# A change to a kernel

A Trainium2 kernel in raw Bass. Each change is traced through the code before it is run; then its result is given, and at the end why.

## The inputs

From the reference program:

~~~python
kernel_name = 'mk_adj_ffn_d1_adj_r2_2343b5'
~~~

The reference program's inputs, by name, type and shape:

~~~text
x: float32 [2048, 512]
adj: float32 [2048, 2048]
L0_gnn_W: float32 [8, 512, 64]
L0_gnn_a1: float32 [8, 64]
L0_gnn_a2: float32 [8, 64]
L0_gnn_W1: float32 [256, 512]
L0_gnn_b1: float32 [256]
L0_gnn_W2: float32 [128, 256]
L0_gnn_b2: float32 [128]
L0_gnn_W3: float32 [256, 128]
L0_gnn_b3: float32 [256]
L0_gnn_W4: float32 [512, 256]
L0_gnn_b4: float32 [512]
L0_ffn_gate_W: float32 [512, 8]
L0_ffn_gate_b: float32 [8]
L0_ffn_expert_W: float32 [8, 512, 512]
L0_ffn_expert_b: float32 [8, 512]
~~~

## The kernel

This version passes the check below. Parts that the changes do not touch are left out, as marked.

~~~python
from contextlib import ExitStack
import concourse.bass as bass
from concourse import mybir
ALU = mybir.AluOpType
ACT = mybir.ActivationFunctionType
AX = mybir.AxisListType
F32 = mybir.dt.float32
F32R = mybir.dt.float32r
BF16 = mybir.dt.bfloat16
RMAX = bass.bass_isa.ReduceOp.max
P = 128
N = 2048
F = 512
H = 8
D = 64
DX = D + 1
NT = N // P
KF = F // P
CH = 512
NC = N // CH
TC = CH // P
E = 8
# ... lines 23 to 30 left out
TOPK = 2
NS = (TOPK * N + E * (P - 1)) // P
XR = 3
STEEP = float(2 ** 64)
def layer_kernel(nc, x, adj_t, w, a1, a2, w1, b1, w2, b2, w3, b3, w4, b4,
                 gate_w, gate_b, expert_w, expert_b, ident, head_pick, before, route, prefix, out):
    with ExitStack() as whole:
        def sb(stack, name, shape, dt=F32, side=None):
            return stack.enter_context(nc.sbuf_tensor(name, shape, dt, side=side))
        def ps(stack, name, shape, dt=F32):
            return stack.enter_context(nc.psum_tensor(name, shape, dt))
        def sem(name):
            return whole.enter_context(nc.semaphore(name))
        id_sb = sb(whole, "id_sb", [P, P])
# ... lines 45 to 50 left out
        num = sb(sums_kept, "num", [P, NT, H, DX], side="right")
# ... lines 52 to 60 left out
        with ExitStack() as st:
            xs = sb(st, "xs", [P, NT, F])
            xt_hi = sb(st, "xt_hi", [P, 2, KF, CH], F32R)
            xt_lo = sb(st, "xt_lo", [P, 2, KF, CH], F32R)
# ... lines 65 to 93 left out
            wh_done, wh_out, rows_done, rows_out = sem("wh_done"), sem("wh_out"), sem("rows_done"), sem("rows_out")
            ones_done = sem("ones_done")
            with nc.Block() as block:
# ... lines 97 to 112 left out
                def _(pool):
# ... lines 114 to 118 left out
                    def deviation(k):
                        mine = rstd[:, k * TC:(k + 1) * TC]
# ... lines 121 to 137 left out
                def _(dve):
# ... lines 139 to 153 left out
                    def cut_lo(k):
                        for f in range(KF):
                            dve.wait_ge(xhi_done, k * KF + f + 1)
                            dve.tensor_tensor(xt_lo[:, k % 2, f, :], p_x[:, f, :], xt_hi[:, k % 2, f, :].bitcast(F32),
                                              ALU.subtract).then_inc(xlo_done, 1)
# ... lines 159 to 233 left out
                def _(pe):
                    pe.wait_ge(id_in, 16)
                    def turn(k):
                        for u in range(TC):
                            pe.wait_ge(xn_done, k * TC + u + 1)
                            for f in range(KF):
                                mm = pe.transpose(p_x[:, f, u * P:(u + 1) * P],
                                                  xn[:, u, f * P:(f + 1) * P], id_sb[:])
                                if u == TC - 1:
                                    mm.then_inc(xt_done, 1)
                    def wh(k, tiles):
                        for u in tiles:
                            if k * TC + u >= 2:
                                pe.wait_ge(wh_out, k * TC + u - 1)
                            for f in range(KF):
                                hi, lo = (t[:, k % 2, f, u * P:(u + 1) * P] for t in (xt_hi, xt_lo))
                                pe.matmul(p_wh[:, u % 2, :], hi, w_hi[:, f, :], start=(f == 0), stop=False)
                                pe.matmul(p_wh[:, u % 2, :], hi, w_lo[:, f, :], start=False, stop=False)
                                mm = pe.matmul(p_wh[:, u % 2, :], lo, w_hi[:, f, :], start=False, stop=(f == KF - 1))
                            mm.then_inc(wh_done, 1)
                    def logits(k):
                        if k:
                            pe.wait_ge(rows_out, k)
                        for n, (l, r) in enumerate([(wa_hi, xt_hi), (wa_hi, xt_lo), (wa_lo, xt_hi)]):
                            for f in range(KF):
                                mm = pe.matmul(p_rows[:], l[:, f, :], r[:, k % 2, f, :], start=(n + f == 0), stop=(n == 2 and f == KF - 1))
# ... lines 260 to 272 left out
        with ExitStack() as st:
# ... lines 274 to 302 left out
            with nc.Block() as block:
# ... lines 304 to 310 left out
                def _(pe):
                    for t in range(NT):
                        mm = pe.transpose(p_sd[:, t, :], rows[:, t * P:(t + 1) * P], id_sb[0:2 * H, 0:2 * H])
                    mm.then_inc(sd_done, 1)
                    pe.wait_ge(ones_s, 1)
                    for t in range(NT):
                        mm = pe.matmul(p_cs[:], ones[:], num[:, t, :, 0:D], start=(t == 0), stop=(t == NT - 1))
# ... lines 318 to 381 left out
        RB = 2
        HT = NG * TC
        with ExitStack() as st:
# ... lines 385 to 397 left out
            DXX = 2 * PARTS * DX
            def heads(eng, body):
# ... lines 400 to 404 left out
            with nc.Block() as block:
                @block.sync
                def _(sp):
                    for c in range(1, NC):
                        with sp.Fori(0, NT // 2) as j:
                            sp.wait_ge(conv_done, (c - 1) * (NT // 2) + 1 + j)
                            sp.dma_start(adj_in[:], adj_tiles[:, bass.ds(j * 2, 2), c * CH:(c + 1) * CH]).then_inc(adj_in_s, 16)
                @block.gpsimd
                def _(pool):
                    pool.sem_inc(conv_done, 1)
                    pool.sem_inc(sums_used, 3)
                    def scale_head(n, c, h, hb):
                        pool.wait_ge(acc_read, TC * n + 2 * TC)
                        pool.tensor_tensor(sums[:, hb], sums[:, hb],
                                           scale[:, c * TC:(c + 1) * TC, h, :].unsqueeze(3).broadcast_to([P, TC, 2, DX]),
                                           ALU.mult).then_inc(scaled, 1)
                        mine = num[:, c * TC:(c + 1) * TC, h, :]
                        pool.wait_ge(scaled, 4 * n + 1)
                        pool.tensor_tensor(mine, sums[:, hb, :, 0, :], sums[:, hb, :, 1, :], ALU.add).then_inc(sums_used, 1)
                        pool.wait_ge(sums_used, n + 4)
                        pool.tensor_scalar(empty[:], num[:, c * TC:(c + 1) * TC, h, D], 0.0, None, ALU.is_equal).then_inc(scaled, 1)
                        pool.wait_ge(scaled, 4 * n + 2)
                        pool.tensor_tensor(mean[:], colsum[:, h:h + 1, :].broadcast_to([P, TC, DX]),
                                           empty[:].unsqueeze(2).broadcast_to([P, TC, DX]), ALU.mult).then_inc(scaled, 1)
                        pool.wait_ge(scaled, 4 * n + 3)
                        pool.tensor_tensor(mine, mine, mean[:], ALU.add).then_inc(scaled, 1)
# ... lines 431 to 440 left out
                def _(act):
                    act.sem_inc(relu_done, 2 * NG * JG)
                    def body(n, c, h, hb, cb):
                        act.wait_ge(s_ready, n + 1)
                        for g in range(NG):
                            act.wait_ge(m1_used, n * NG + g + 1)
                            act.wait_ge(m0_ready, n * NG + g + 1)
                            for j in range(JG):
                                t = g * JG + j
                                act.activation(m1[:, g, j, :], p_s[:, hb, :], ACT.Relu, scale=STEEP,
                                               bias=steep_d[:, t, bass.ds(h, 1)]).then_inc(relu_done, 1)
                    heads(act, body)
                @block.vector
                def _(dve):
                    dve.sem_inc(m0_ready, NG)
                    dve.memset(fill[:], 0.0).then_inc(fill_s, 1)
                    def evacuate(n, hb):
                        dve.wait_ge(sums_used, n + 1)
                        for i in range(TC):
                            dve.wait_ge(tiles_done, n * HT + TC + i + 1)
                            dve.tensor_reduce(sums[:, 1 - hb, i], p_acc[:, i, 0:DXX].rearrange("p (m k d) -> p m d k", m=2, k=PARTS),
                                              AX.X, ALU.add).then_inc(acc_read, 1)
                    def body(n, c, h, hb, cb):
                        dve.wait_ge(conv_done, c * (NT // 2) + 1)
                        for g in range(NG):
                            edges = adj_bf[:, cb, g * JG:(g + 1) * JG, :]
                            dve.wait_ge(relu_done, (n * NG + g) * JG + (2 * NG + 1) * JG)
                            dve.tensor_tensor(m1[:, g], m1[:, g], edges, ALU.min).then_inc(m1_ready, 1)
                            dve.wait_ge(tiles_done, (n * NG + g) * TC + TC)
                            dve.wait_ge(m1_ready, n * NG + g + 1)
                            dve.tensor_tensor(m0[:, g % RB], edges, m1[:, g], ALU.subtract).then_inc(m0_ready, 1)
                            if g == 0:
                                evacuate(n, hb)
# ... lines 474 to 476 left out
                def _(pe):
# ... lines 478 to 483 left out
                    def body(n, c, h, hb, cb):
                        for g in range(NG):
                            if g == 1:
                                pe.wait_ge(relu_done, n * NG * JG + 2 * NG * JG)
                                pe.matmul(p_s[:, 1 - hb, :], pick[:, bass.ds(h + 1, 1), :].rearrange("p a c -> p (a c)"),
                                          s_rows3[:, bass.ds(c * CH, CH)], start=True, stop=True).then_inc(s_ready, 1)
                            pe.wait_ge(m1_ready, n * NG + g + 1)
                            for i in range(TC):
                                if g == 0:
                                    pe.wait_ge(acc_read, n * TC + i + 1)
                                for j in range(JG):
                                    mm = pe.matmul(p_acc[:, i, 0:DXX // 2], m1[:, g, j, i * P:(i + 1) * P],
                                                   uv[:, g * JG + j, bass.ds(h, 1), 0].rearrange("p a k d -> p (a k d)"),
                                                   start=(g == 0 and j == 0), stop=False, skip_group_check=True)
                            mm.then_inc(m1_used, 1)
                            pe.wait_ge(m0_ready, n * NG + g + 1 + NG)
                            for i in range(TC):
                                for j in range(JG):
                                    mm = pe.matmul(p_acc[:, i, DXX // 2:DXX], m0[:, g % RB, j, i * P:(i + 1) * P],
                                                   uv[:, g * JG + j, bass.ds(h, 1), 1].rearrange("p a k d -> p (a k d)"),
                                                   start=False, stop=(g == NG - 1 and j == JG - 1), skip_group_check=True)
                                mm.then_inc(tiles_done, 1)
# ... lines 506 to 508 left out
        x2 = sb(late, "x2", [P, NT, F])
        scores = sb(late, "scores", [P, NT, E])
        route_sb = sb(late, "route_sb", [P, P + NS + 1 + NT + 1])
# ... lines 512 to 515 left out
        ew_raw = sb(raw_kept, "ew_raw", [P, E, KF, F])
        ew_in, small_in, xn2_out = sem("ew_in"), sem("small_in"), sem("xn2_out")
        with ExitStack() as st:
            layers = [("w1", w1, F, F1), ("w2", w2, F1, F2), ("w3", w3, F2, F3), ("w4", w4, F3, F), ("gate", gate_w, F, E)]
            cut = {}
            for name, src, k, m_ in layers:
# ... lines 522 to 532 stand in the diff
            stats = sb(st, "stats2", [P, TC, 6])
            mv = sb(st, "mv2", [P, TC, 2])
            rstd = sb(st, "rstd2", [P, TC])
            half = sb(st, "half2", [P, TC])
            eps = sb(st, "eps2", [P, TC])
            p_t = ps(st, "p_t", [P, KF, CH])
            p_m = ps(st, "p_m", [P, 4, CH])
            raw_in = [sem(f"raw_in{i}") for i in range(5)]
# ... lines 541 to 547 stand in the diff
                sem("xb_s"), sem("x2_s"), sem("stat_s"), sem("mean_s"), sem("var_s"), sem("rstd_s"))
            xn2_s, turned2, n_hi, n_lo, g_done, g_out = (
                sem("xn2_s"), sem("turned2"), sem("n_hi"), sem("n_lo"), sem("g_done"), sem("g_out"))
            raw, at = {}, 0
            flat = x2[:].rearrange("p t f -> p (t f)")
            for name, src, k, m_ in layers:
                raw[name] = flat[:, at:at + k // P * m_].rearrange("p (k m) -> p k m", m=m_)
                at += k // P * m_
            def spare(c):
                return num[:, c * TC:(c + 1) * TC].rearrange("p t h d -> p (t h d)")[:, 0:TC * F].rearrange("p (t f) -> p t f", f=F)
            def steps(stage_parts):
                for k in range(-1, NC + 2):
                    for lag, part in stage_parts:
                        if 0 <= k - lag < NC:
                            part(k - lag)
# ... lines 563 to 571 stand in the diff
                def _(sp):
                    for i, (name, src, k, m_) in enumerate(layers):
                        sp.dma_start(raw[name], src.rearrange("(k p) m -> p k m", p=P)).then_inc(raw_in[i], 16)
                    for dst, src in ((b1_sb, b1), (b2_sb, b2), (b3_sb, b3)):
# ... lines 576 to 588 left out
                    steps([(0, load), (2, store_norm)])
                @block.gpsimd
                def _(pool):
                    pool.memset(half[:], -0.5).then_inc(half_s, 1)
                    pool.memset(eps[:], LN_EPS).then_inc(half_s, 1)
                    pool.wait_ge(half_s, 2)
# ... lines 595 to 603 stand in the diff
                        pool.wait_ge(xb_in[c], 16)
                        pool.tensor_tensor(spare(c), spare(c), b4_sb[:].unsqueeze(1).broadcast_to([P, TC, F]), ALU.add).then_inc(xb_s, 1)
                    def deviation(c):
                        pool.wait_ge(mean_s, TC * (c + 1))
# ... lines 608 to 614 stand in the diff
                        if c:
                            dve.wait_ge(h_out, c)
                        dve.reciprocal(rden[:], num[:, c * TC:(c + 1) * TC, :, D]).then_inc(rden_s, 1)
                        if c == 0:
                            heads_out(dve, c)
                    def negative(c):
# ... lines 621 to 636 stand in the diff
                            dve.tensor_tensor(et_lo[:, f, :], p_t[:, f, :], et_hi[:, f, :].bitcast(F32), ALU.subtract).then_inc(e_lo, 1)
                    def hidden_lo(c, first, slots):
                        for n, slot in enumerate(slots, first):
                            dve.wait_ge(y_act, c * 10 + 2 * n + 2)
                            dve.tensor_tensor(y_lo[:, slot, :], y_f[:, slot, :], y_hi[:, slot, :].bitcast(F32), ALU.subtract).then_inc(y_cut, 1)
                    def layer_out(c):
                        dve.wait_ge(xb_s, c + 1)
                        for i in range(TC):
                            dve.wait_ge(mm_done, c * 9 + 6 + i)
                            dve.tensor_tensor(x2[:, c * TC + i, :], p_m[:, i, :], spare(c)[:, i, :], ALU.add).then_inc(x2_s, 1)
# ... lines 647 to 651 left out
                    def norm(c):
                        dve.wait_ge(rstd_s, c + 1)
                        for i in range(TC):
                            dve.tensor_scalar(spare(c)[:, i, :], x2[:, c * TC + i, :], mv[:, i, 0:1], rstd[:, i:i + 1],
                                              ALU.subtract, ALU.mult).then_inc(xn2_s, 1)
                    def norm_lo(c):
# ... lines 658 to 666 stand in the diff
                        if c == 0:
                            for i, (name, src, k, m_) in enumerate(layers):
                                act.wait_ge(raw_in[i], 16)
                                act.activation(cut[name][0][:], raw[name], ACT.Copy).then_inc(raw_hi, 1)
                            act.wait_ge(b_in, 64)
# ... lines 672 to 677 stand in the diff
                            act.activation(et_hi[:, f, :], p_t[:, f, :], ACT.Copy).then_inc(e_hi, 1)
                    hidden = [(0, b1_sb[:, 0:1], 0), (1, b1_sb[:, 1:2], 1), (2, b2_sb[:, 0:1], 0),
                              (0, b3_sb[:, 0:1], 0), (1, b3_sb[:, 1:2], 1)]
                    def relu(c, which):
                        for n in which:
                            bank, bias, slot = hidden[n]
                            act.wait_ge(mm_done, c * 9 + (5 if n == 3 else n + 1))
                            act.activation(y_f[:, slot, :], p_m[:, bank, :], ACT.Relu, bias=bias).then_inc(y_act, 1)
                            act.activation(y_hi[:, slot, :], p_m[:, bank, :], ACT.Relu, bias=bias).then_inc(y_act, 1)
                    def norm_hi(c):
# ... lines 688 to 699 stand in the diff
                        w_h, w_l = cut[name]
                        for n, (l, r) in enumerate([(w_h, hi), (w_l, hi), (w_h, lo)]):
                            for f in range(k):
                                mm = pe.matmul(dst, l[:, f, o * P:(o + 1) * P], r[:, f, :], start=(n + f == 0), stop=(n == 2 and f == k - 1))
                        return mm
                    def turn(src, done):
                        for f in range(KF):
                            for i in range(TC):
                                mm = pe.transpose(p_t[:, f, i * P:(i + 1) * P], src[:, i, f * P:(f + 1) * P], id_sb[:])
                            mm.then_inc(done, 1)
                    def turn_enc(c):
# ... lines 711 to 717 stand in the diff
                        pe.wait_ge(e_lo, (c + 1) * KF)
                        if c:
                            pe.wait_ge(x2_s, c * TC - 2)
                        for o in range(F1 // P):
                            product(p_m[:, o, :], "w1", o, KF, et_hi, et_lo).then_inc(mm_done, 1)
                    def layer2(c):
# ... lines 724 to 726 left out
                        product(p_m[:, 2, :], "w2", 0, 2, y_hi, y_lo).then_inc(mm_done, 1)
                    def layer3(c):
                        pe.wait_ge(y_cut, c * 5 + 3)
                        for o in range(F3 // P):
                            product(p_m[:, o, :], "w3", o, 1, y_hi, y_lo).then_inc(mm_done, 1)
                    def layer4(c):
# ... lines 733 to 735 left out
                        w_h, w_l = cut["w4"]
                        for i in range(TC):
                            for n, (l, r) in enumerate([(y_hi, w_h), (y_hi, w_l), (y_lo, w_h)]):
                                for f in range(2):
                                    mm = pe.matmul(p_m[:, i, :], l[:, f, i * P:(i + 1) * P], r[:, f, :],
                                                   start=(n + f == 0), stop=(n == 2 and f == 1))
                            mm.then_inc(mm_done, 1)
                    def turn_norm(c):
                        pe.wait_ge(xn2_s, (c + 1) * TC)
                        if c + 1 < NC:
                            pe.wait_ge(e_lo, (c + 2) * KF)
                        turn(spare(c), turned2)
# ... lines 748 to 760 stand in the diff
            ew_lo = sb(st, "ew_lo", [P, E, KF, F], F32R)
            ew_hi = sb(st, "ew_hi", [P, E, KF, F], F32R)
            xt_hi = sb(st, "xt_hi2", [P, XR, F], F32R)
# ... lines 764 to 769 stand in the diff
            col = sb(st, "col", [P, 4, NT])
            ahead = sb(st, "ahead", [P, NT + 1, E])
            pos_e = sb(st, "pos_e", [P, NT, E])
            base = sb(st, "base", [P, 2, E])
            pos = sb(st, "pos", [P, 2, NT])
            tile_no = sb(st, "tile_no", [P, 2 * NT])
            wts = sb(st, "wts", [P, 2, NT])
            pos_u = sb(st, "pos_u", [P, 2, NT], mybir.dt.uint32)
            ids = sb(st, "ids", [P, NS], mybir.dt.uint32)
            slot_e = sb(st, "slot_e", [P, NS], mybir.dt.int32)
            p_t = ps(st, "p_t2", [P, XR, F])
            p_y = ps(st, "p_y", [P, XR, F])
            p_r = ps(st, "p_r", [P, F])
            xg, y_ring = ring[:, 0:XR, :], ring[:, XR:2 * XR, :]
            work = ring[:].rearrange("p r f -> p (r f)")
# ... lines 785 to 791 stand in the diff
            cmp_s = cmp.rearrange("p (s e) -> p s e", e=E)
# ... lines 793 to 799 stand in the diff
            tile_t = route_sb[:, P + NS + 1:P + NS + 1 + NT]
            own_p = route_sb[:, P + NS + 1 + NT:P + NS + 2 + NT]
            eb_in, sc_step, ex2_s, ewhi_s, ewlo_s = sem("eb_in"), sem("sc_step"), sem("ex2_s"), sem("ewhi_s"), sem("ewlo_s")
            prefix_done, node_done, q_scaled, ids_done = sem("prefix_done"), sem("node_done"), sem("q_scaled"), sem("ids_done")
            xg_in = [sem(f"xg_in{r}") for r in range(XR)]
            turned3, xthi_s, xtlo_s, y_done, y_s = sem("turned3"), sem("xthi_s"), sem("xtlo_s"), sem("y_done"), sem("y_s")
            y_out = [sem(f"y_out{r}") for r in range(XR)]
            GB = E
            back_in = [sem(f"back_in{i}") for i in range(GB)]
            mixed, out_s = sem("mixed"), sem("out_s")
            AT_SEL, AT_PR, AT_Q, AT_R = 9, 11, 26, 29
            DVE_CUTS = (2, 5, 7)
            def slot_tiles(eng, body):
# ... lines 813 to 817 left out
            with nc.Block() as block:
                @block.sync
                def _(sp):
                    sp.wait_ge(node_done, 1)
                    for e in range(E):
                        sp.dma_start(eb_bc[:, e, :], expert_b[e].partition_broadcast(P)).then_inc(eb_in, 16)
                    def body(s, k, r, last):
                        sp.wait_ge(y_s, s + 1 + XR)
                        sp.dma_start(y_d.rearrange("(s p) f -> s p f", p=P)[bass.ds(s, 1)].rearrange("a p f -> p (a f)"),
                                     y_ring[:, r, :]).then_inc(y_out[r], 16)
# ... lines 828 to 833 left out
                def _(pool):
                    for e in range(E):
                        if e not in DVE_CUTS:
                            pool.wait_ge(ewhi_s, e + 1)
                            pool.tensor_tensor(ew_lo[:, e], ew_raw[:, e], ew_hi[:, e].bitcast(F32), ALU.subtract).then_inc(ewlo_s, 1)
                    pool.wait_ge(xn2_out, 16 * NC)
                    pool.wait_ge(ids_done, 1)
                    for s in range(NS):
                        if s >= XR:
                            pool.wait_ge(turned3, s - XR + 1)
                        pool.indirect_dma_start(xg[:, s % XR, :], None, xn2_d,
                                                bass.IndirectOffsetOnAxis(ap=ids[:, s:s + 1], axis=0)).then_inc(xg_in[s % XR], 16)
                    for r in range(XR):
                        pool.wait_ge(y_out[r], 16 * (NS // XR + 1))
                    for i in range(2 * NT):
                        if i >= GB:
                            pool.wait_ge(mixed, i - GB + 1)
                        pool.indirect_dma_start(back[:, i % GB, :], None, y_d,
                                                bass.IndirectOffsetOnAxis(ap=pos_u[:, i % 2, i // 2:i // 2 + 1], axis=0)).then_inc(back_in[i % GB], 16)
                @block.scalar
                def _(act):
                    act.wait_ge(ew_in, 16 * E)
                    def cut_hi(e):
                        act.activation(ew_hi[:, e], ew_raw[:, e], ACT.Copy).then_inc(ewhi_s, 1)
# ... lines 858 to 865 left out
                    act.activation(one_q[:, :, 0, :], own_q, ACT.Copy, scale=own_p).then_inc(q_scaled, 1)
                    def body(s, k, r, last):
                        act.wait_ge(turned3, s + 1)
                        act.activation(xt_hi[:, r, :], p_t[:, r, :], ACT.Copy).then_inc(xthi_s, 1)
                    slot_tiles(act, body)
                @block.vector
                def _(dve):
                    steps = [0]
                    def step(ins):
                        steps[0] += 1
                        ins.then_inc(sc_step, 1)
                        dve.wait_ge(sc_step, steps[0])
                    def cut_lo(e):
                        dve.wait_ge(ewhi_s, e + 1)
                        dve.tensor_tensor(ew_lo[:, e], ew_raw[:, e], ew_hi[:, e].bitcast(F32), ALU.subtract).then_inc(ewlo_s, 1)
                    for r in range(XR):
# ... lines 882 to 887 stand in the diff
                    own = scores[:].unsqueeze(3).broadcast_to([P, NT, E, E])
                    dve.wait_ge(xn2_out, 16 * NC)
                    step(dve.tensor_tensor(eq, other, own, ALU.is_equal))
                    tri_e = tri[:].rearrange("p (e f) -> p e f", e=E)
                    step(dve.tensor_tensor(eq, eq, tri_e.unsqueeze(1).broadcast_to([P, NT, E, E]), ALU.mult))
                    step(dve.tensor_tensor(gt, other, own, ALU.is_gt))
                    step(dve.tensor_tensor(gt, gt, eq, ALU.add))
# ... lines 895 to 900 stand in the diff
                    step(dve.tensor_tensor(pr[:], scores[:], col[:, 0, :].unsqueeze(2).broadcast_to([P, NT, E]), ALU.subtract))
                    assert steps[0] == AT_PR
                    dve.wait_ge(prefix_done, 1)
                    step(dve.tensor_copy(ahead[:], p_r[:, 0:(NT + 1) * E].rearrange("p (t e) -> p t e", e=E)))
                    step(dve.tensor_tensor(cmp_n, ahead[:, NT, :].unsqueeze(2).broadcast_to([P, E, NT]),
                                           bound[:, 0:NT].unsqueeze(1).broadcast_to([P, E, NT]), ALU.is_gt))
                    step(dve.tensor_reduce(base[:, 0, :], cmp_n, AX.X, ALU.add))
                    step(dve.tensor_tensor(cmp_e, tri_e, base[:, 0:1, :].broadcast_to([P, E, E]), ALU.mult))
                    step(dve.tensor_reduce(base[:, 0, :], cmp_e, AX.X, ALU.add))
                    step(dve.tensor_scalar(base[:, 1, :], base[:, 0, :], float(P), None, ALU.mult))
                    step(dve.tensor_tensor(pos_e[:], ahead[:, 0:NT, :], base[:, 1:2, :].broadcast_to([P, NT, E]), ALU.add))
                    step(dve.tensor_tensor(pos_e[:], pos_e[:], sel[:], ALU.mult))
                    step(dve.tensor_reduce(pos[:, 1, :], pos_e[:], AX.X, ALU.max))
                    step(dve.tensor_reduce(pos[:, 0, :], pos_e[:], AX.X, ALU.add))
                    step(dve.tensor_tensor(pos[:, 0, :], pos[:, 0, :], pos[:, 1, :], ALU.subtract))
                    by_node = pos[:].rearrange("p a t -> p (a t)")
# ... lines 917 to 941 stand in the diff
                    step(dve.tensor_tensor(pr[:], pr[:], col[:, 1, :].unsqueeze(2).broadcast_to([P, NT, E]), ALU.mult))
                    step(dve.scalar_tensor_tensor(pr[:], pr[:], W_THRES, sel[:], ALU.max, ALU.mult))
                    step(dve.tensor_reduce(col[:, 2, :], pr[:], AX.X, ALU.add))
                    step(dve.tensor_scalar(col[:, 2, :], col[:, 2, :], float(TOPK), None, ALU.mult))
                    step(dve.reciprocal(col[:, 3, :], col[:, 2, :]))
                    step(dve.tensor_tensor(pr[:], pr[:], col[:, 3, :].unsqueeze(2).broadcast_to([P, NT, E]), ALU.mult))
                    step(dve.tensor_tensor(pos_e[:], pos_e[:], pos[:, 1, :].unsqueeze(2).broadcast_to([P, NT, E]), ALU.is_equal))
                    step(dve.tensor_tensor(pos_e[:], pr[:], pos_e[:], ALU.mult))
                    step(dve.tensor_tensor(pr[:], pr[:], pos_e[:], ALU.subtract))
                    step(dve.tensor_reduce(wts[:, 1, :], pos_e[:], AX.X, ALU.add))
# ... lines 952 to 969 stand in the diff
                            i = 2 * t + a
                            dve.wait_ge(back_in[i % GB], 16 * (i // GB + 1))
                            if a:
                                dve.wait_ge(mixed, i)
                            dve.scalar_tensor_tensor(x2[:, t, :], back[:, i % GB, :], wts[:, a, t:t + 1], x2[:, t, :],
                                                     ALU.mult, ALU.add).then_inc(mixed, 1)
                @block.tensor
                def _(pe):
# ... lines 978 to 981 left out
                    for t in range(NT):
                        mm = pe.matmul(counts[:, t + 1:, :], prefix_sb[:, 1, :], sel_bf[:, t:t + 1, :].broadcast_to([P, NT - t, E]),
                                       start=False, stop=(t == NT - 1), skip_group_check=True)
                    mm.then_inc(prefix_done, 1)
                    pe.wait_ge(q_scaled, 1)
                    pe.wait_ge(sc_step, AT_R)
                    for i in range(2 * NT):
                        mm = pe.matmul(p_r[:, 256:256 + 2 * NS], one_r[:, i, :], one_q[:, i].rearrange("p a s -> p (a s)"),
                                       start=(i == 0), stop=(i == 2 * NT - 1))
                    mm.then_inc(node_done, 1)
                    def turn(k, r):
                        pe.wait_ge(xg_in[r], k * 16 + 16)
                        for f in range(KF):
                            mm = pe.transpose(p_t[:, r, f * P:(f + 1) * P], xg[:, r, f * P:(f + 1) * P], id_sb[:])
                        mm.then_inc(turned3, 1)
                    def body(s, k, r, last):
                        if not last:
                            turn(k + (r + 1) // XR, (r + 1) % XR)
                        e = pe.value_load(slot_e[0:1, bass.ds(s, 1)], min_val=0, max_val=E - 1)
                        pe.wait_ge(xtlo_s, s + 1)
                        pe.wait_ge(y_s, s + 1)
                        for f in range(KF):
                            hi, lo = xt_hi[:, r, f * P:(f + 1) * P], xt_lo[:, r, f * P:(f + 1) * P]
                            w_h, w_l = (w_[:, bass.ds(e, 1), f, :].rearrange("p a f -> p (a f)") for w_ in (ew_hi, ew_lo))
                            pe.matmul(p_y[:, r, :], hi, w_h, start=(f == 0), stop=False)
                            pe.matmul(p_y[:, r, :], hi, w_l, start=False, stop=False)
                            mm = pe.matmul(p_y[:, r, :], lo, w_h, start=False, stop=(f == KF - 1))
                        mm.then_inc(y_done, 1)
# ... lines 1010 to 1054 left out
~~~

## The check

Each version is built for the chip and then run in the instruction-level simulator with its race detector on. The run must end, and the outputs must be finite and agree with the reference within bounds. A version can fail by a data race, a semaphore race, a deadlock, NaN or inf, wrong values, a read of memory that it has not written, or a refusal by the build. The simulator fills memory that was never written with NaN and refuses most reads of bytes that still belong to an earlier tile.

## Change 1, to the kernel above

~~~diff
--- before.py
+++ after.py
@@ -522,11 +522,12 @@
                 cut[name] = (sb(st, name + "_hi", [P, k // P, m_], F32R), sb(st, name + "_lo", [P, k // P, m_], F32R))
             b1_sb, b2_sb, b3_sb = sb(st, "b1_sb", [P, F1 // P]), sb(st, "b2_sb", [P, F2 // P]), sb(st, "b3_sb", [P, F3 // P])
             b4_sb = sb(st, "b4_sb", [P, F])
-            h_sb = sb(st, "h_sb", [P, TC, F])
+            h_sb = sb(st, "h_sb", [P, 2, TC, F])
             e_sb = sb(st, "e_sb", [P, TC, F])
             et_hi = sb(st, "et_hi", [P, KF, CH], F32R)
             et_lo = sb(st, "et_lo", [P, KF, CH], F32R)
             y_f = sb(st, "y_f", [P, 2, CH])
+            g_rows = y_f[0:E, 1, :]
             y_hi = sb(st, "y_hi", [P, 2, CH], F32R)
             y_lo = sb(st, "y_lo", [P, 2, CH], F32R)
             rden = sb(st, "rden", [P, TC, H])
@@ -541,7 +542,7 @@
             b_in, raw_hi, raw_lo = sem("b_in"), sem("raw_hi"), sem("raw_lo")
             xb_in = [sem(f"xb_in{c}") for c in range(NC)]
             half_s, rden_s, h_out, min_s = sem("half_s"), sem("rden_s"), sem("h_out"), sem("min_s")
-            shifted, exp_s, enc_s = sem("shifted"), sem("exp_s"), sem("enc_s")
+            exp_s, enc_s, gr_out, g_turned = sem("exp_s"), sem("enc_s"), sem("gr_out"), sem("g_turned")
             turned, e_hi, e_lo = sem("turned"), sem("e_hi"), sem("e_lo")
             mm_done, y_act, y_cut = sem("mm_done"), sem("y_act"), sem("y_cut")
             xb_s, x2_s, stat_s, mean_s, var_s, rstd_s = (
@@ -563,9 +564,9 @@
             def heads_out(eng, c):
                 mine = num[:, c * TC:(c + 1) * TC]
                 eng.wait_ge(rden_s, c + 1)
-                if c:
-                    eng.wait_ge(turned, c * KF)
-                eng.tensor_tensor(h_sb[:].rearrange("p t (h d) -> p t h d", h=H), mine[:, :, :, 0:D],
+                if c >= 2:
+                    eng.wait_ge(turned, (c - 1) * KF)
+                eng.tensor_tensor(h_sb[:, c % 2].rearrange("p t (h d) -> p t h d", h=H), mine[:, :, :, 0:D],
                                   rden[:].unsqueeze(3).broadcast_to([P, TC, H, D]), ALU.mult).then_inc(h_out, 1)
             with nc.Block() as block:
                 @block.sync
@@ -595,9 +596,6 @@
                     def heads(c):
                         if c:
                             heads_out(pool, c)
-                    def shift(c):
-                        pool.wait_ge(min_s, c + 1)
-                        pool.tensor_scalar(h_sb[:], h_sb[:], 0.0, -1.0, ALU.max, ALU.add).then_inc(shifted, 1)
                     def residual(c):
                         if c == 0:
                             pool.wait_ge(b_in, 64)
@@ -608,7 +606,7 @@
                         pool.tensor_tensor(rstd[:], mv[:, :, 1], eps[:], ALU.add).then_inc(var_s, 1)
                         pool.wait_ge(var_s, c + 1)
                         pool.tensor_tensor(rstd[:], rstd[:], half[:], ALU.pow).then_inc(rstd_s, 1)
-                    steps([(-1, heads), (1, deviation), (-1, shift), (-1, residual)])
+                    steps([(-1, heads), (0, residual), (1, deviation)])
                 @block.vector
                 def _(dve):
                     def inverse(c):
@@ -621,16 +619,15 @@
                         dve.wait_ge(h_out, c + 1)
                         if c:
                             dve.wait_ge(enc_s, c)
-                        dve.tensor_scalar(e_sb[:], h_sb[:], 0.0, None, ALU.min).then_inc(min_s, 1)
+                        dve.tensor_scalar(e_sb[:], h_sb[:, c % 2], 0.0, None, ALU.min).then_inc(min_s, 1)
                     def cut_weights(c):
                         if c == 0:
                             for i, (name, src, k, m_) in enumerate(layers):
                                 dve.wait_ge(raw_hi, i + 1)
                                 dve.tensor_tensor(cut[name][1][:], raw[name], cut[name][0][:].bitcast(F32), ALU.subtract).then_inc(raw_lo, 1)
                     def elu(c):
-                        dve.wait_ge(exp_s, c + 1)
-                        dve.wait_ge(shifted, c + 1)
-                        dve.tensor_tensor(h_sb[:], h_sb[:], e_sb[:], ALU.add).then_inc(enc_s, 1)
+                        dve.wait_ge(exp_s, 2 * c + 2)
+                        dve.scalar_tensor_tensor(h_sb[:, c % 2], e_sb[:], -1.0, h_sb[:, c % 2], ALU.add, ALU.add).then_inc(enc_s, 1)
                     def enc_lo(c):
                         for f in range(KF):
                             dve.wait_ge(e_hi, c * KF + f + 1)
@@ -658,9 +655,9 @@
                         for f in range(KF):
                             dve.wait_ge(n_hi, c * KF + f + 1)
                             dve.tensor_tensor(et_lo[:, f, :], p_t[:, f, :], et_hi[:, f, :].bitcast(F32), ALU.subtract).then_inc(n_lo, 1)
-                    steps([(2, norm), (1, lambda c: hidden_lo(c, 0, (0, 1))), (2, norm_lo),
+                    steps([(2, norm), (-1, inverse), (1, lambda c: hidden_lo(c, 0, (0, 1))), (2, norm_lo),
                            (1, lambda c: hidden_lo(c, 2, (0,))), (0, elu), (0, cut_weights), (1, lambda c: hidden_lo(c, 3, (0, 1))),
-                           (0, enc_lo), (-1, inverse), (1, layer_out), (-1, negative)])
+                           (0, enc_lo), (-1, negative), (1, layer_out)])
                 @block.scalar
                 def _(act):
                     def cut_weights(c):
@@ -672,6 +669,7 @@
                     def exp(c):
                         act.wait_ge(min_s, c + 1)
                         act.activation(e_sb[:], e_sb[:], ACT.Exp).then_inc(exp_s, 1)
+                        act.activation(h_sb[:, c % 2], h_sb[:, c % 2], ACT.Relu).then_inc(exp_s, 1)
                     def enc_hi(c):
                         for f in range(KF):
                             act.wait_ge(turned, c * KF + f + 1)
@@ -688,12 +686,15 @@
                         for f in range(KF):
                             act.wait_ge(turned2, c * KF + f + 1)
                             act.activation(et_hi[:, f, :], p_t[:, f, :], ACT.Copy).then_inc(n_hi, 1)
+                    def rows_out(c):
+                        act.wait_ge(g_done, c + 1)
+                        act.activation(g_rows, p_m[0:E, 3, :], ACT.Copy).then_inc(gr_out, 1)
                     def scores_out(c):
-                        act.wait_ge(g_done, c + 1)
+                        act.wait_ge(g_turned, c + 1)
                         act.activation(scores[:, c * TC:(c + 1) * TC, :], p_m[:, 3, 0:TC * E].rearrange("p (t e) -> p t e", e=E),
                                        ACT.Copy).then_inc(g_out, 1)
                     steps([(0, cut_weights), (1, lambda c: relu(c, (0, 1))), (2, norm_hi), (1, lambda c: relu(c, (2,))),
-                           (2, scores_out), (1, lambda c: relu(c, (3, 4))), (0, enc_hi), (-1, exp)])
+                           (2, rows_out), (2, scores_out), (1, lambda c: relu(c, (3, 4))), (0, enc_hi), (-1, exp)])
                 @block.tensor
                 def _(pe):
                     def product(dst, name, o, k, hi, lo):
@@ -711,7 +712,7 @@
                         pe.wait_ge(enc_s, c + 1)
                         if c >= 2:
                             pe.wait_ge(n_lo, (c - 1) * KF)
-                        turn(h_sb, turned)
+                        turn(h_sb[:, c % 2], turned)
                     def layer1(c):
                         if c == 0:
                             pe.wait_ge(raw_lo, len(layers))
@@ -748,13 +749,16 @@
                     def gate(c):
                         pe.wait_ge(n_lo, (c + 1) * KF)
                         w_h, w_l = cut["gate"]
+                        for n, (l, r) in enumerate([(w_h, et_hi), (w_l, et_hi), (w_h, et_lo)]):
+                            for f in range(KF):
+                                mm = pe.matmul(p_m[0:E, 3, :], l[:, f, :], r[:, f, :], start=(n + f == 0), stop=(n == 2 and f == KF - 1))
+                        mm.then_inc(g_done, 1)
+                    def turn_scores(c):
+                        pe.wait_ge(gr_out, c + 1)
                         for i in range(TC):
-                            for n, (l, r) in enumerate([(et_hi, w_h), (et_hi, w_l), (et_lo, w_h)]):
-                                for f in range(KF):
-                                    mm = pe.matmul(p_m[:, 3, i * E:(i + 1) * E], l[:, f, i * P:(i + 1) * P], r[:, f, :],
-                                                   start=(n + f == 0), stop=(n == 2 and f == KF - 1))
-                        mm.then_inc(g_done, 1)
-                    steps([(1, layer1), (2, turn_norm), (1, layer2), (2, gate), (1, layer3), (0, turn_enc), (1, layer4)])
+                            mm = pe.transpose(p_m[:, 3, i * E:(i + 1) * E], g_rows[:, i * P:(i + 1) * P], id_sb[0:E, 0:E])
+                        mm.then_inc(g_turned, 1)
+                    steps([(1, layer1), (2, turn_norm), (1, layer2), (2, gate), (1, layer3), (2, turn_scores), (0, turn_enc), (1, layer4)])
         sums_kept.close()
         raw_kept.close()
         with ExitStack() as st:
@@ -764,6 +768,9 @@
             xt_lo = sb(st, "xt_lo2", [P, XR, F], F32R)
             ring = sb(st, "ring", [P, 2 * XR, F])
             eb_bc = sb(st, "eb_bc", [P, E, F])
+            iota_bf = sb(st, "iota_bf", [P, P], BF16)
+            tile_t_bf = sb(st, "tile_t_bf", [P, NT], BF16)
+            rest_bf = sb(st, "rest_bf", [P, 2 * NT], BF16)
             sel = sb(st, "sel", [P, NT, E])
             sel_bf = sb(st, "sel_bf", [P, NT + 1, E], BF16)
             pr = sb(st, "pr", [P, NT, E])
@@ -785,7 +792,7 @@
             EE = NT * E * E
             gt = work[:, 0:EE].rearrange("p (t e f) -> p t e f", t=NT, e=E)
             eq = work[:, EE:2 * EE].rearrange("p (t e f) -> p t e f", t=NT, e=E)
-            ge = work[:, 0:2 * NT * (NS + 1)].rearrange("p (t s) -> p t s", t=2 * NT)
+            ge = work[:, 0:NT * (NS + 1)].bitcast(BF16).rearrange("p (t s) -> p t s", t=2 * NT)
             cmp = work[:, 2 * NT * (NS + 1):][:, 0:NS * E]
             cmp_n = cmp[:, 0:E * NT].rearrange("p (e k) -> p e k", e=E)
             cmp_e = cmp[:, 0:E * E].rearrange("p (e f) -> p e f", e=E)
@@ -793,7 +800,7 @@
             QW = 2 * NT * NS
             one_q = work[:, 2 * XR * F - QW:].bitcast(BF16).rearrange("p (t a s) -> p t a s", t=2 * NT, a=2)
             one_r = eb_bc[:, E // 2:, :].rearrange("p e f -> p (e f)").bitcast(BF16).rearrange("p (t r) -> p t r", t=2 * NT)
-            own_q = eb_bc[:, 0:E // 2, :].rearrange("p e f -> p (e f)")[:, 0:QW].rearrange("p (t s) -> p t s", t=2 * NT)
+            own_q = eb_bc[:, 0:E // 2, :].rearrange("p e f -> p (e f)")[:, 0:QW // 2].bitcast(BF16).rearrange("p (t s) -> p t s", t=2 * NT)
             back = eb_bc
             iota_r = route_sb[:, 0:P]
             bound = route_sb[:, P:P + NS + 1]
@@ -882,6 +889,7 @@
                         dve.sem_inc(y_out[r], 16)
                     dve.sem_inc(y_s, XR)
                     dve.wait_ge(small_in, 64)
+                    dve.tensor_copy(tile_t_bf[:], tile_t)
                     step(dve.tensor_tensor(scores[:], scores[:], gb_sb[:].unsqueeze(1).broadcast_to([P, NT, E]), ALU.add))
                     step(dve.tensor_scalar(scores[:], scores[:], GATE_EPS, None, ALU.max))
                     other = scores[:].unsqueeze(2).broadcast_to([P, NT, E, E])
@@ -895,6 +903,7 @@
                     step(dve.tensor_reduce(sel[:], gt, AX.X, ALU.add))
                     step(dve.tensor_scalar(sel[:], sel[:], float(TOPK), None, ALU.is_lt))
                     dve.memset(sel_bf[:, NT, :], 0.0)
+                    dve.tensor_copy(iota_bf[:], iota_r)
                     step(dve.tensor_copy(sel_bf[:, 0:NT, :], sel[:]))
                     assert steps[0] == AT_SEL
                     step(dve.tensor_reduce(col[:, 0, :], scores[:], AX.X, ALU.max))
@@ -917,25 +926,38 @@
                     step(dve.tensor_tensor(ge, by_node.unsqueeze(2).broadcast_to([P, 2 * NT, NS + 1]),
                                            bound.unsqueeze(1).broadcast_to([P, 2 * NT, NS + 1]), ALU.is_ge))
                     step(dve.tensor_reduce(tile_no[:], ge, AX.X, ALU.add))
-                    step(dve.scalar_tensor_tensor(tile_no[:], tile_no[:], -float(P), by_node, ALU.mult, ALU.add))
+                    step(dve.scalar_tensor_tensor(rest_bf[:], tile_no[:], -float(P), by_node, ALU.mult, ALU.add))
                     step(dve.tensor_tensor(own_q, ge[:, :, 0:NS], ge[:, :, 1:NS + 1], ALU.subtract))
                     assert steps[0] == AT_Q
                     for a in range(2):
                         at = slice(a * NT, (a + 1) * NT)
-                        step(dve.tensor_tensor(one_q[:, at, 1, :], own_q[:, at, :], tile_t.unsqueeze(2).broadcast_to([P, NT, NS]), ALU.mult))
-                    step(dve.tensor_tensor(one_r, iota_r.unsqueeze(1).broadcast_to([P, 2 * NT, P]),
-                                           tile_no[:].unsqueeze(2).broadcast_to([P, 2 * NT, P]), ALU.is_equal))
+                        step(dve.tensor_tensor(one_q[:, at, 1, :], own_q[:, at, :], tile_t_bf[:].unsqueeze(2).broadcast_to([P, NT, NS]), ALU.mult))
+                    step(dve.tensor_tensor(one_r, iota_bf[:].unsqueeze(1).broadcast_to([P, 2 * NT, P]),
+                                           rest_bf[:].unsqueeze(2).broadcast_to([P, 2 * NT, P]), ALU.is_equal))
                     assert steps[0] == AT_R
                     step(dve.tensor_tensor(cmp_s, base[:, 1:2, :].broadcast_to([P, NS, E]), bound[:, 0:NS].unsqueeze(2).broadcast_to([P, NS, E]), ALU.is_le))
                     begun = col[:].rearrange("p a t -> p (a t)")[:, 0:NS]
                     step(dve.tensor_reduce(begun, cmp_s, AX.X, ALU.add))
                     step(dve.tensor_scalar(slot_e[:], begun, -1.0, None, ALU.add))
+                    cut_lo(DVE_CUTS[0])
                     dve.wait_ge(node_done, 1)
                     step(dve.tensor_copy(ahead[:].rearrange("p t e -> p (t e)")[:, 0:2 * NS], p_r[:, 256:256 + 2 * NS]))
                     by_slot = ahead[:].rearrange("p t e -> p (t e)")[:, 0:2 * NS].rearrange("p (a s) -> p a s", a=2)
                     dve.scalar_tensor_tensor(ids[:], by_slot[:, 1, :], float(P), by_slot[:, 0, :], ALU.mult, ALU.add).then_inc(ids_done, 1)
-                    for e in DVE_CUTS:
+                    for e in DVE_CUTS[1:]:
                         cut_lo(e)
+                    def lo(s, r):
+                        dve.wait_ge(xthi_s, s + 1)
+                        dve.tensor_tensor(xt_lo[:, r, :], p_t[:, r, :], xt_hi[:, r, :].bitcast(F32), ALU.subtract).then_inc(xtlo_s, 1)
+                    def body(s, k, r, last):
+                        if not last:
+                            lo(s + 1, (r + 1) % XR)
+                        dve.wait_ge(y_done, s + 1)
+                        dve.wait_ge(y_out[r], k * 16 + 16)
+                        e = dve.value_load(slot_e[0:1, bass.ds(s, 1)], min_val=0, max_val=E - 1)
+                        dve.tensor_tensor(y_ring[:, r, :], p_y[:, r, :], eb_bc[:, bass.ds(e, 1), :].rearrange("p a f -> p (a f)"),
+                                          ALU.add).then_inc(y_s, 1)
+                    lo(0, 0)
                     dve.wait_ge(ex2_s, 1)
                     step(dve.tensor_reduce(col[:, 1, :], pr[:], AX.X, ALU.add))
                     step(dve.reciprocal(col[:, 1, :], col[:, 1, :]))
@@ -952,18 +974,6 @@
                     step(dve.tensor_reduce(wts[:, 0, :], pr[:], AX.X, ALU.add))
                     step(dve.tensor_copy(pos_u[:], pos[:]))
                     dve.wait_ge(eb_in, 16 * E)
-                    def lo(s, r):
-                        dve.wait_ge(xthi_s, s + 1)
-                        dve.tensor_tensor(xt_lo[:, r, :], p_t[:, r, :], xt_hi[:, r, :].bitcast(F32), ALU.subtract).then_inc(xtlo_s, 1)
-                    def body(s, k, r, last):
-                        if not last:
-                            lo(s + 1, (r + 1) % XR)
-                        dve.wait_ge(y_done, s + 1)
-                        dve.wait_ge(y_out[r], k * 16 + 16)
-                        e = dve.value_load(slot_e[0:1, bass.ds(s, 1)], min_val=0, max_val=E - 1)
-                        dve.tensor_tensor(y_ring[:, r, :], p_y[:, r, :], eb_bc[:, bass.ds(e, 1), :].rearrange("p a f -> p (a f)"),
-                                          ALU.add).then_inc(y_s, 1)
-                    lo(0, 0)
                     slot_tiles(dve, body)
                     for t in range(NT):
                         for a in range(2):
~~~

### Trace

1. The diff in order.
 - `h_sb` doubles to [P, 2, TC, F]. `g_rows = y_f[0:E, 1, :]` is a new name on `y_f` slot 1.
 - Semaphore `shifted` goes; `gr_out` and `g_turned` come.
 - `heads_out` indexes `c % 2` and waits `turned >= (c-1)*KF` from c = 2.
 - Pool loses `shift`; `residual` moves from lag -1 to 0.
 - Vector: `elu` becomes one scalar_tensor_tensor; `inverse` moves early; `negative` goes before `layer_out`.
 - Scalar: a Relu joins `exp`; `rows_out` precedes `scores_out`.
 - Tensor: `gate` writes p_m[0:E, 3, :]; `turn_scores` transposes it back.
 - Last stage: three bf16 tables; `ge` and `own_q` become bf16; `tile_no` is replaced by `rest_bf`; one `cut_lo` and `lo(0, 0)` move earlier.

2. `h_sb` halves. heads_out(0) and heads_out(1) write halves 0 and 1, which have no earlier reader. heads_out(2) waits turned >= 4, the end of turn_enc(0); heads_out(3) waits 8. `rden` is guarded by `h_out >= c` in `inverse`.

3. ELU for c = 1. negative(1) waits h_out 2 and enc_s 1, reads half 1, writes e_sb, and raises min_s to 2. Scalar then runs Exp in place on e_sb and Relu in place on half 1, bringing exp_s to 4. `elu` waits 2*1+2 = 4 and forms (e - 1) + relu(h). Only Scalar raises exp_s, so 4 means both ended. Could Relu overwrite h before `negative` has read it? min_s is raised by that reader, so no. The removed `shifted` wait leaves with its only writer.

4. Queue cycles at trip k.
 - Vector: norm(k-2), inverse(k+1), hidden_lo(k-1), norm_lo(k-2), elu(k), enc_lo(k), negative(k+1), layer_out(k-1).
 - Pool: heads(k+1), residual(k), deviation(k-1).
 - heads(k+1) needs rden_s k+2 from an early Vector item and turned k*KF from trip k-1. negative(k+1) needs that heads.
 - layer_out(k-1) waits xb_s k, met by residual(k-1) in Pool's previous trip. deviation(k-1) waits for layer_out(k-1), and the next norm for deviation.
 - residual(k) needs xb_in[k] from load(k), in the same trip on sync; load's inner lines are left out.
 - First trip, k = -1: inverse(0), which holds heads_out(0), then negative(0) and exp(0). Last trip, k = 5: norm(3), norm_lo(3) and the gate of 3. No cycle appears.

5. Does `g_rows` overwrite a live `y_f` slot 1? Scalar at trip k does relu(k-1, 0 and 1), norm_hi, relu(k-1, 2), rows_out(k-2), scores_out(k-2), relu(k-1, 3 and 4). relu 1 fills slot 1 and hidden_lo reads it for y_lo. rows_out waits g_done, and gate(k-2) stands after layer2(k-1) on the tensor queue. That layer consumes both y_lo slots; its own wait lies in lines 724 to 726. The printed product reads y_lo, made from y_f, so layer2's correctness already demands that cut. At k = 5 the last readers, hidden_lo(3, slots 0 and 1), feed layer4(3), which precedes gate(3). In the other direction, scores_out waits g_turned, so the transposes have read g_rows before relu 4 rewrites slot 1. The alias holds both ways.

6. Bank 3 of p_m. gate's outputs are [8, 512] fp32, exactly 2 KiB, with 128x8 stationary and 128x512 moving operands. It waits n_lo, which follows norm and hence the layer_out that read bank 3. rows_out waits g_done; turn_scores waits gr_out before writing columns 0 to 31; scores_out waits g_turned. Meanwhile layer3 uses banks 0 and 1. layer4(k-1) next writes bank 3; its wait is left out, yet g_out still means c+1 chunks read, its old meaning. turn_scores stands ahead of layer4. The Trainium skill states that first_mm clears written bits rather than data, so four transposes into one bank keep each other's values.

7. Cycle through the new round trip: rows_out(k-2) blocks Scalar until gate(k-2); scores_out blocks until turn_scores(k-2), which stands behind layer3(k-1). layer3 waits y_cut (k-1)*5+3, made from relu(k-1, 2), already issued on Scalar. The tensor queue thus reaches turn_scores and frees Scalar. norm_hi(k-2) also precedes rows_out and feeds gate. This closes.

8. Operands: the transpose takes [8, 128] fp32 at partition 0 with id_sb[0:8, 0:8] and yields [128, 8]. et_hi now moves instead of standing still; enc_hi(k) rewrites it only after turn_enc(k), which follows gate(k-2). The Trainium skill says matmuls complete in program order, so gate's reads are over.

9. Space. NS = 5112 // 128 = 39. F1 = 256, F2 = 128 and F3 = 256 follow from the layer loops.
 - MLP stage: num 33280, x2 32768, scores 512, route 740, ew_raw 65536, cuts 20736, b4 2048, h_sb 16384, e_sb 8192, et pair 16384, y buffers 12288, id 512, small ones about 324: 209704.
 - Last stage: ew pair 131072, xt pair 12288, ring 12288, eb_bc 16384, x2 32768, scores 512, route 740, id 512, named small buffers from sel to slot_e 4008: 210572 with the three tables' 352 excluded, 210924 included.
 - The limit is about 208 KiB. Buffers in unprinted lines add to both. The MLP total stays under the last stage's passing total, unless unprinted buffers live only in it; the last stage grows just 352 bytes. No overflow is shown.

10. bf16 tables. ge needs 32*40 = 1280 elements; 640 words give 1280. own_q needs 1248; 624 words give 1248. Values: ge and own_q are 0 or 1, tile numbers stay within 0 to 15, and the row remainder spans 128 integers near zero, so all are exact in eight significant bits. tile_no stays fp32, so no reduction accumulates into bf16. The step asserts 9, 11, 26 and 29 keep their counts, because the two added copies are outside `step`.

11. Are tile_t_bf and iota_bf ready when read? Both are copied after `small_in` 64, which already covers route_sb. Their readers come after many `step` waits on later instructions of the same engine. The Trainium skill makes VectorE strict FIFO and holds that the next op starts once the pipe is empty; the stale-read warning concerns consecutive ops, and an intervening op removes it. rest_bf is written under `step`.

12. Moved work: cut_lo(2) waits ewhi_s 3. Scalar's cut order is left out, but nothing printed there waits on node_done. lo(0, 0) waits xthi_s 1, reached by ids_done, gather 0, turn 0 and Scalar's body 0; none awaits the weight steps. ex2_s is Scalar work ahead of slot_tiles or among the left-out lines before it. xt_lo[0] has no earlier reader, and the weight steps touch pr, col, sel, pos_e, pos, pos_u and wts, outside `ring`. PE's early slot_e load follows ids_done through xg_in.

13. The riskiest access is rows_out's write of y_f[0:8, 1, :] between two hidden layers. It is closed by `act.wait_ge(g_done, c + 1)` before it and `act.wait_ge(g_turned, c + 1)` after it. The remaining doubt is space and the unprinted waits. The forecast is that the version passes.

Verdict before the run: it passes the check (chance of passing: 85 in 100).

### Result

The version failed with a data race.

~~~text
RaceCondition: Single-core race (core 0)
WRITE(tile_t_bf) without proper synchronization with prior op READ(num) that updates xn2_out to 64, but this WRITE only waited on xn2_out >= 16. The prior op is SDMA packets on HWDGE queue of SP (qSPDynamicHW) engines 0,1,2,3,4,5,6,7,8,9,10,11,12,13,14,15 (#72 on engine 0).
Prior Instruction I-4093 :  SP DMACopy wait:S[xn2_s]>=16 out=[dt.float32@xn2_d_set+786432:[[512, 128], [65536, 4], [1, 512]]] in=[dt.float32@num_set+6240:[[8320, 128], [512, 4], [1, 512]]] queue=qSPDynamicHW mode=Copy oob_is_err=True cce_op=AluOpType.bypass single_packet=False ant_dge_precooked=True  update:S[xn2_out]+=16
Current Instruction I-5486 : DVE TensorCopy wait:S[small_in]>=64 out=[dt.bfloat16@tile_t_bf_set:[[16, 128], [1, 16]]] in=[dt.float32@route_sb_set+168:[[185, 128], [1, 16]]] 
~~~

## Trying a fix

The current instruction is Vector's copy into `tile_t_bf`, waiting only `small_in` 64. The prior one is SP's DMA I-4093, which reads `num` into `xn2_d` and raises `xn2_out` to 64; the copy is covered only to 16. `spare(c)` is a view of `num`, and the stores of four chunks count 16 * NC = 64. `sums_kept.close()` frees `num`, so `tile_t_bf` can take its bytes while the last stores still read them. The added `dve.tensor_copy(tile_t_bf[:], tile_t)` stands before Vector's `dve.wait_ge(xn2_out, 16 * NC)`; step 11 checked only its input and readers. A repair can put the write behind that wait. Moving the copy beside the `iota_bf` copy does so without delaying the score steps. The other two tables are already written behind it.

~~~diff
--- before.py
+++ after.py
@@ -890,5 +890,4 @@
                     dve.sem_inc(y_s, XR)
                     dve.wait_ge(small_in, 64)
-                    dve.tensor_copy(tile_t_bf[:], tile_t)
                     step(dve.tensor_tensor(scores[:], scores[:], gb_sb[:].unsqueeze(1).broadcast_to([P, NT, E]), ALU.add))
                     step(dve.tensor_scalar(scores[:], scores[:], GATE_EPS, None, ALU.max))
@@ -905,4 +904,5 @@
                     dve.memset(sel_bf[:, NT, :], 0.0)
                     dve.tensor_copy(iota_bf[:], iota_r)
+                    dve.tensor_copy(tile_t_bf[:], tile_t)
                     step(dve.tensor_copy(sel_bf[:, 0:NT, :], sel[:]))
                     assert steps[0] == AT_SEL
~~~

All four stores have finished reading `num` before the moved copy writes. Its first reader, the `one_q` product after `AT_Q`, still follows many waited steps. The copy raises no semaphore, so the counts 9, 11, 26 and 29 stand, and no space is added. The remaining risk is a second fault in the last stage that this stop hid, such as the earlier `lo(0, 0)` or a bf16 view; the printed order shows none, so a pass is likely. Chance of passing: 90 in 100.

The patched version passed the check.

The run confirms that the reported race is gone and that no second fault hides behind it in the simulator; the patched version was not run on a chip. The patch cures the fault, since the write now follows all four stores, and the whole change stays. It gives up only the copy's chance to run while the last stores are in flight. Any place after the `xn2_out` wait would do as well that leaves a waited `step` between the copy and the `one_q` products.

## Why change 1 failed

The rule, borne out by the message, is that bytes freed by `sums_kept.close()` may be rewritten by a compute engine only once it is ordered after the completion of the DMAs that still read them. Before the change Vector's instructions ahead of `dve.wait_ge(xn2_out, 16 * NC)` wrote only `scores`, which was allocated before that close, so that wait stood ahead of all of Vector's writes to the freed bytes.

On a chip the store could carry table bytes into `xn2_d`, which the expert stage gathers. The hazard is real though timing-dependent; not run.

The trace in hindsight. Step 11 went wrong. It asked "Are tile_t_bf and iota_bf ready when read?" and never asked who last used the bytes under the new names. Step 9 counted the tables' 352 bytes but not whose freed space they could take. Its figure of 4008 bytes for the buffers from `sel` to `slot_e` is also wrong: the printed shapes sum to 3496, so its last-stage totals should read 210060 and 210412, though its conclusion on space is unchanged. Step 1's "`tile_no` is replaced by `rest_bf`" holds only for the remainder; `tile_no` still takes the reduction, as step 10 has it.

The printed code gave part of the warning: `spare(c)` is a view of `num`, Vector still waits for `xn2_out` in the last stage, and `sums_kept.close()` precedes the new allocations. The lines of `store_norm` are left out; that its DMAs read `num` comes from the message.

Step 11 also overstated the Vector page, which says that the drain is no data-visibility fence and that an op not held starts earlier. Its point about an intervening op does stand there. Step 13 consequently named the wrong riskiest access: the `g_rows` alias raised no report, and the patched version keeps it and passes.

To carry over. When a change adds a buffer in a stage that reuses freed memory, check that its first write is ordered after every remaining access to the old buffer, and not only against its own source and readers.
